# A change to a kernel

A Trainium2 kernel in raw Bass. Each change is traced through the code before it is run; then its result is given, and at the end why.

## The inputs

The reference program's inputs, by name, type and shape:

~~~text
L0_attn_x: float32 [16, 256, 128]
L0_attn_Wq: float32 [4096, 128]
L0_attn_bq: float32 [4096]
L0_attn_Wk: float32 [512, 128]
L0_attn_bk: float32 [512]
L0_attn_Wv: float32 [512, 128]
L0_attn_bv: float32 [512]
L0_attn_Wo: float32 [128, 4096]
L0_attn_bo: float32 [128]
L0_attn_sinks: float32 [64]
L0_ffn_gate_kernel: float32 [128, 16]
L0_ffn_gate_bias: float32 [16]
L0_ffn_w_gate: float32 [16, 128, 64]
L0_ffn_w_up: float32 [16, 128, 64]
L0_ffn_w_down: float32 [16, 64, 128]
L0_ffn_sw_gate: float32 [128, 128]
L0_ffn_sw_up: float32 [128, 128]
L0_ffn_sw_down: float32 [128, 128]
L0_c: float32 [16, 128]
L0_wmod: float32 [128, 768]
L1_attn_wq_lat: float32 [128, 32]
L1_attn_wk_lat: float32 [128, 32]
L1_attn_wv_lat: float32 [128, 32]
L1_attn_wq_heads: float32 [32, 128]
L1_attn_wk_heads: float32 [32, 128]
L1_attn_wv_heads: float32 [32, 128]
L1_attn_w_proj: float32 [128, 128]
L1_attn_b_proj: float32 [128]
L1_ffn_phi_w: float32 [2048, 128]
L1_ffn_phi_b: float32 [2048]
L1_ffn_expert_w: float32 [64, 128, 128]
L1_ffn_expert_b: float32 [64, 128]
L1_c: float32 [16, 128]
L1_wmod: float32 [128, 768]
L2_attn_miu_x: float32 [1, 1, 128]
L2_attn_lambda_: float32 [5, 1, 1, 128]
L2_attn_A_lora: float32 [128, 160]
L2_attn_B_lora: float32 [5, 32, 128]
L2_attn_td_miu: float32 [1, 1, 128]
L2_attn_td_A: float32 [128, 64]
L2_attn_td_B: float32 [64, 128]
L2_attn_u: float32 [2, 64]
L2_attn_Wr: float32 [128, 128]
L2_attn_Wk: float32 [128, 128]
L2_attn_Wv: float32 [128, 128]
L2_attn_Wg: float32 [128, 128]
L2_attn_Wo: float32 [128, 128]
L2_attn_gn_gamma: float32 [128]
L2_attn_gn_beta: float32 [128]
L2_ffn_Wg: float32 [16, 128]
L2_ffn_W1: float32 [16, 128, 128]
L2_ffn_b1: float32 [16, 128]
L2_ffn_W2: float32 [16, 128, 128]
L2_ffn_b2: float32 [16, 128]
L2_ffn_W3: float32 [16, 128, 128]
L2_ffn_b3: float32 [16, 128]
L2_c: float32 [16, 128]
L2_wmod: float32 [128, 768]
L3_attn_Wq: float32 [128, 128]
L3_attn_bq: float32 [128]
L3_attn_Wk: float32 [128, 128]
L3_attn_bk: float32 [128]
L3_attn_Wv: float32 [128, 128]
L3_attn_bv: float32 [128]
L3_attn_Wo: float32 [128, 128]
L3_attn_bo: float32 [128]
L3_ffn_Wg: float32 [8, 128]
L3_ffn_W1: float32 [8, 256, 128]
L3_ffn_W2: float32 [8, 128, 256]
L3_ffn_W3: float32 [8, 256, 128]
L3_c: float32 [16, 128]
L3_wmod: float32 [128, 768]
~~~

## The kernel

This version passes the check below. Parts that the changes do not touch are left out, as marked.

~~~python
from contextlib import ExitStack
import numpy as np
import concourse.bass as bass
from concourse import mybir
F32 = mybir.dt.float32
I32 = mybir.dt.int32
U32 = mybir.dt.uint32
BF16 = mybir.dt.bfloat16
F32R = mybir.dt.float32r
ALU = mybir.AluOpType
ACT = mybir.ActivationFunctionType
AX = mybir.AxisListType.X
P = 128
NB = 16
NT = 32
# ... lines 16 to 41 left out
        self.sem, self.n = sem, 0
    def then(self, inst):
        inst.then_inc(self.sem, 1)
        self.n += 1
        return self.n
    def hold(self, e):
        if self.n:
            e.wait_ge(self.sem, self.n)
class Sig:
    def __init__(self, sem, base):
        self.sem, self.base = sem, base
    def __call__(self, v):
        return self.sem, self.base + v
def past(e, sig, v):
    if v > 0:
        e.wait_ge(sig.sem, sig.base + v)
def done(inst, sig, when=True):
    if when:
        inst.then_inc(sig.sem, 1)
class Region:
    def __init__(self, ap, width_):
        self.ap, self.w, self.at = ap, width_, 0
    def get(self, n):
        a = self.at
        self.at += n
        assert self.at <= self.w, (self.at, self.w)
        return self.ap[:, a:a + n]
    def many(self, n, w):
        return [self.get(w) for _ in range(n)]
# ... lines 71 to 78 left out
def sems(k, kind, **totals):
    out = {}
    for n, total in totals.items():
        key = f"{kind}_{n}"
        if key not in k.counted:
            k.counted[key] = [k.ctx.enter_context(k.nc.semaphore(key)), 0]
        sem, base = k.counted[key]
# ... lines 86 to 91 stand in the diff
    k.counted = {}
    sem = lambda n: ctx.enter_context(nc.semaphore(n))
    one = lambda n: Sig(sem(n), 0)
    k.cd, k.cp, k.ca, k.cq = (Chain(sem(f"s_{n}")) for n in ("dve", "pe", "act", "pool"))
    k.dsem = {n: sem(f"d_{n}") for n in list(PACKS) + ["x", "out"]}
    k.d_row, k.d_add = sem("d_row"), sem("d_add")
    k.d_in = [sem(f"d_in{i}") for i in range(3)]
    k.hrow = nc.dram_tensor("hrow_dram", (NB * 256, 256), F32, kind="Internal").ap()
    k.crow = nc.dram_tensor("crow_dram", (16, NB * 256), F32, kind="Internal").ap()
    sb = lambda n, w: ctx.enter_context(nc.sbuf_tensor(n, [P, w], F32))
    k.X = sb("X", 4096)
    k.HT = sb("HT", 4096)
# ... lines 104 to 106 left out
    k.C_tile = sb("C", width(CONST))
    k.C = views(k.C_tile, CONST)
# ... lines 109 to 117 left out
    k.s_row, k.s_rows = (one(f"s_gate_{n}") for n in ("row", "rows"))
    k.s_mexp, k.s_msT, k.s_mmm, k.s_mod = (one(f"s_mod_{n}") for n in ("exp", "sT", "mm", "mod"))
    k.n_stats = 0
    k.bank = [ctx.enter_context(nc.psum_tensor(f"ps{i}", [P, 512], F32)) for i in range(8)]
    return k
def load(k, e, name, tile):
    w = width(PACKS[name])
    e.dma_start(tile[:, 0:w], k.dram[name][:, :]).then_inc(k.dsem[name], 16)
def transpose(k, e, out, in_):
    return e.transpose(out, in_, k.C["ident"])
# ... lines 128 to 146 left out
def modulation_act(k, m, e):
    e.wait_ge(k.dsem["mods"], 16)
    for l in range(4):
        done(e.activation(m.e1[:, 16 * l:16 * l + 16], m.M[f"c{l}"], ACT.Exp, bias=0.0, scale=-1.0), k.s_mexp, l == 3)
def modulation_pe(k, m, e):
    e.wait_ge(k.dsem["const"], 16)
# ... lines 153 to 167 left out
def modulation_last_dve(k, m, e):
    c = k.cd
    e.wait_ge(k.dsem["const"], 16)
# ... lines 171 to 176 left out
    c.then(e.tensor_scalar(a, g, 0.0, 2.0, ALU.is_ge, ALU.mult))
    c.hold(e)
    c.then(e.tensor_scalar(a, a, -1.0, None, ALU.add))
    c.then(e.scalar_tensor_tensor(out=b, in0=g, scalar=-1.0, in1=g, op0=ALU.mult, op1=ALU.max))
    c.hold(e)
    c.then(e.tensor_scalar(b, b, 0.25, None, ALU.max))
    c.hold(e)
    e.tensor_tensor(g, a, b, ALU.mult).then_inc(k.s_mod.sem, 1)
def gate_rows_plan(k, l, no):
    g = K()
# ... lines 187 to 196 stand in the diff
def gate_rows_act(k, g, e, banks):
    for h in range(4):
        e.wait_ge(*k.s_row(4 * g.no + h + 1))
        e.activation(k.gbbc[:, 512 * h:512 * h + 512], banks[h % 2][:, :], ACT.Copy).then_inc(k.s_rows.sem, 1)
def layernorm_plan(k, l, sub, no, region, th=None):
    n = K()
    n.no, n.s_c, n.th = no, 96 * l + 48 * sub, th
# ... lines 204 to 210 left out
def layernorm_dve(k, n, e, between=None):
# ... lines 212 to 216 left out
    for i in range(NT):
        if i > 7:
            e.wait_ge(*k.s_turned(32 * n.no + i - 7))
        e.tensor_scalar(n.xn[i % 8], k.X[:, i * 128:(i + 1) * 128], n.mean[:, i:i + 1], n.rstd[:, i:i + 1],
                        ALU.subtract, ALU.mult).then_inc(k.s_xn.sem, 1)
        if i == 7 and between is not None:
            between()
def layernorm_pe(k, n, e, logits=None):
# ... lines 225 to 236 left out
    e.activation(n.v1, n.v1, ACT.Sqrt, bias=0.0, scale=1.0).then_inc(k.s_std.sem, 1)
# ... lines 238 to 263 left out
def group_rows_dve(k, n, e, B, js):
    for j in js:
        i = 4 * B + j
        past(e, k.s_turned, (32 * n.no + i - 7) if i > 7 else 0)
        e.tensor_scalar(n.xn[i % 8], k.X[:, i * 128:(i + 1) * 128], n.mean[:, i:i + 1], n.rstd[:, i:i + 1],
                        ALU.subtract, ALU.mult).then_inc(k.s_xn.sem, 1)
# ... lines 270 to 279 left out
def attention_plan(k, l, no, w, t_w):
    a = K()
    a.l, a.w, a.t_w, a.no = l, w, t_w, no
    a.nG, a.HG, a.d, a.CH = 8, 8, 64, 4
    a.scale = a.d ** -0.5
# ... lines 285 to 306 left out
    a.s = sems(k, "a", zero=2, part=4, keys=a.groups // 2, early=u, half=3 * u, merged=2 * u, masked=3 * u, shift=u, sshift=u, exps=u, sexp=u, inv=u, norm=2 * u, turn=2 * u,
# ... lines 308 to 318 left out
def attention_pe(k, a, e):
    s, w = a.s, a.w
    h0 = 16 * a.no
    taken = lambda step, n: a.uses[step, n] + 1
# ... lines 323 to 377 left out
    def values(i):
# ... lines 379 to 416 left out
def attention_dve(k, a, e):
    s, w, c_ = a.s, a.w, k.cd
# ... lines 419 to 421 left out
    e.scalar_tensor_tensor(out=a.isold, in0=k.C["ident"], scalar=-NEG, in1=k.C["mwin"][:, 0:128], op0=ALU.mult,
                           op1=ALU.add).then_inc(s["part"].sem, 1)
    e.tensor_tensor(a.isnew, k.C["ident"], k.C["tri"], ALU.add).then_inc(s["part"].sem, 1)
    for r in range(2):
        rows = slice(64 * r, 64 * r + 64)
# ... lines 427 to 445 left out
                            a.side[:, 256:512].rearrange("p (t w) -> p t w", t=2), bv, ALU.add).then_inc(s["free"].sem, 1)
# ... lines 447 to 449 left out
    old = k.C["mwin"][:, 0:128].unsqueeze(1).broadcast_to([P, 2, 128])
# ... lines 451 to 454 left out
    def mask(i, bank):
        sm, mx = a.Sm[i % 2], a.mxs[i % 4]
# ... lines 457 to 465 left out
    both = lambda ap: ap.rearrange("p (t h) -> p t h", t=2)
# ... lines 467 to 475 left out
    def shift(i):
        ng, tk = a.ngs[i % 4], a.tks[i % 4]
        q0 = 8 * (i // 2 % a.nG) + 4 * (i % 2)
        over = lambda ap: ap[:, q0:q0 + 4].unsqueeze(1).broadcast_to([P, 2, 4])
# ... lines 480 to 533 left out
def attention_act(k, a, e):
# ... lines 535 to 544 left out
    def weights(i, first, last):
        for x in range(first, last):
            c = 4 + x if x < 4 else x - 4
            at, w_ = 128 * x, 128
            done(e.activation(a.Pr[i % 4][:, at:at + w_], a.Sm[i % 2][:, at:at + w_], ACT.Exp,
                              bias=a.ngs[i % 4][:, c:c + 1], scale=a.scale,
                              accum_out=a.dens[i % 4][:, c:c + 1]), s["exps"], x == 7)
    def turned(i):
# ... lines 553 to 586 left out
def attention_pool(k, a, e):
# ... lines 588 to 591 left out
        e.memset(pt[:, 0:1024], 0.0).then_inc(s["zero"].sem, 1)
    for i in range(a.units):
        e.wait_ge(*s["inv"](i + 1))
        for at, c in ((0, 4), (512, 0)):
            pr = a.Pr[i % 4][:, at:at + 512].rearrange("p (h t) -> p h t", h=4)
# ... lines 597 to 602 left out
    a.l, a.no, a.causal, a.w, a.t_w, a.norm = l, no, causal, w, t_w, norm
    a.scale = 8 ** -0.5
# ... lines 605 to 610 left out
    a.whole, a.mb, a.junk = R.many(2, 512), R.many(2, 256), [k.W2[:, 384 * i:384 * i + 384] for i in range(2)]
    a.mx, a.rin = R.many(2, 32), R.many(2, 16)
    a.pick, a.hb = R.get(256).bitcast(BF16), R.get(16).bitcast(BF16)
    a.wo, a.msel, a.rows = R.get(128), R.get(4), [R.many(2, 32) for _ in range(2)]
    a.bga = R.get(16)
    a.mT = [R.get(128).bitcast(BF16) for _ in range(2)]
# ... lines 617 to 670 left out
def heads_pe(k, a, e, steps):
    s, w = a.s, a.w
    e.wait_ge(*a.t_w)
    for step, n in steps:
# ... lines 675 to 680 left out
        elif step == "far":
            b, c = divmod(n, 4)
            q, kk, m, at = *heads_part(a, n), a.mT[b % 2], 256 * (c % 2)
# ... lines 684 to 700 left out
        elif step in ("near0", "near1"):
            b, c = divmod(n, 4)
            q, kk, h, to = *heads_part(a, n), int(step[4]), 256 * (c % 2)
# ... lines 704 to 728 left out
        elif step in ("lat", "q0", "q1", "k0", "k1", "v"):
# ... lines 730 to 755 left out
        elif step in ("nat0", "nat1"):
# ... lines 757 to 787 left out
def heads_enter_dve(k, a, e):
    s, w, c_ = a.s, a.w, k.cd
    e.wait_ge(*a.t_w)
    c_.then(e.tensor_reduce(a.msel, k.C["ident"].rearrange("p (g x t) -> p x g t", g=4, t=2)[:, 0:4, :, :],
                            mybir.AxisListType.XY, ALU.add))
# ... lines 793 to 795 left out
    turned = k.C["ident"].rearrange("p (g c d) -> p c g d", g=2, c=2)
# ... lines 797 to 803 left out
        done(e.tensor_scalar(a.pick[:, 128 * c:128 * c + 128], k.C["ones"], a.msel[:, c:c + 1], -1.0, ALU.mult, ALU.mult),
             s["ready"], c == 3)
def heads_dve(k, a, e, steps):
    s, w, c_ = a.s, a.w, k.cd
    filled = lambda step, n: s["side"](a.uses[step, n] + 1)
    e.wait_ge(*s["ready"](5))
    for step, n in steps:
# ... lines 811 to 819 left out
        elif step in ("near0", "near1"):
            b, c = divmod(n, 4)
            mx = a.mx[b % 2].rearrange("p (q g c) -> p q g c", q=2, g=4)
# ... lines 823 to 834 left out
        elif step in PARTS and not a.causal:
            j, m = int(step[1]), 4 * n + PARTS.index(step)
            past(e, s["low"], m - 1)
            o, free = heads_filled(a, e, step, n)
# ... lines 839 to 841 left out
        elif step == "mb":
            mb = a.mb[n % 2].rearrange("p (x w) -> p x w", w=32)
# ... lines 844 to 851 left out
            e.tensor_tensor(mb[:, :, 1:8:2], m3, mb[:, :, 0:8:2], ALU.subtract).then_inc(s["mb"].sem, 1)
        elif step == "pv":
# ... lines 854 to 856 left out
            o, free = heads_filled(a, e, step, n)
            e.tensor_copy(a.oT[b % 2][:, 256 * c:256 * c + 256], o[:, 0:256]).then_inc(free.sem, 1)
        elif step == "v":
# ... lines 860 to 862 left out
            o, free = heads_filled(a, e, step, n)
# ... lines 864 to 870 left out
        elif step in ("nat0", "nat1"):
# ... lines 872 to 875 left out
            o, free = heads_filled(a, e, step, n)
# ... lines 877 to 879 left out
            e.tensor_tensor(o3, n3[:, :, 0:8], a.rin[qt].unsqueeze(2).broadcast_to([P, 16, 8]),
                            ALU.mult).then_inc(free.sem, 1)
        elif step == "wo":
            o, free = heads_filled(a, e, step, n)
            e.tensor_copy(a.wo, o[:, 0:128]).then_inc(free.sem, 1)
        elif step == "x":
            x = k.X[:, n * 256:n * 256 + 256]
            o, free = heads_filled(a, e, step, n)
            e.tensor_tensor(x, x, o[:, 0:256], ALU.add).then_inc(free.sem, 1)
# ... lines 889 to 892 left out
def heads_act(k, a, e, steps):
# ... lines 894 to 896 left out
    for step, n in steps:
        if step == "ht":
            o, free = heads_filled(a, e, step, n)
            group_out_act(k, a.norm, e, n, o)
            e.wait_ge(*k.s_h(16 * a.no + 2 * n + 2))
            e.nop().then_inc(free.sem, 1)
# ... lines 903 to 909 left out
        elif step == "lat":
            if n >= 2:
                e.wait_ge(*filled("v", n - 2))
            o, free = heads_filled(a, e, step, n)
            e.activation(a.lats[n % 2][0:96, :], o[0:96, 0:256], ACT.Copy, bias=0.0, scale=1.0).then_inc(free.sem, 1)
        elif step in PARTS:
# ... lines 916 to 918 left out
            sign, mask = k.C["split"][:, at:at + 1], k.C["split"][:, at + 1:at + 2]
            past(e, s["far"], 8 * (2 * n + j - 4))
            if a.causal:
                past(e, s["low"], m - 1)
                o, free = heads_filled(a, e, step, n)
                e.activation(a.whole[m % 2], o[:, :], ACT.Copy, bias=0.0, scale=mask)
                e.activation(dst, o[:, :], ACT.Copy, bias=0.0, scale=sign).then_inc(free.sem, 1)
            else:
                e.wait_ge(*heads_taken(a, step, n))
                e.activation(dst, a.whole[m % 2], ACT.Copy, bias=0.0, scale=sign)
                e.activation(a.whole[m % 2], a.whole[m % 2], ACT.Copy, bias=0.0, scale=mask).then_inc(s["high"].sem, 1)
        elif step == "mt":
            past(e, s["far"], 16 * (n - 1))
            o, free = heads_filled(a, e, step, n)
            e.activation(a.mT[n % 2], o[:, 0:256], ACT.Copy, bias=0.0, scale=1.0).then_inc(free.sem, 1)
        elif step == "out":
# ... lines 935 to 938 left out
            o, free = heads_filled(a, e, step, n)
            e.activation(a.yT[n % 2], o[:, 0:256], ACT.Identity, bias=a.bga[:, n:n + 1],
                         scale=k.modT[:, 96 * a.l + 32 + n:96 * a.l + 33 + n]).then_inc(free.sem, 1)
        elif step == "back":
            if n >= 2:
                e.wait_ge(*filled("out", n - 2))
            o, free = heads_filled(a, e, step, n)
            e.activation(a.oc[n % 2], o[:, 0:256], ACT.Copy, bias=0.0, scale=1.0).then_inc(free.sem, 1)
def heads_enter_pool(k, a, e):
    s = a.s
    e.wait_ge(*a.begin)
    for i in range(2):
# ... lines 951 to 953 left out
        e.memset(a.mb[i], 0.0).then_inc(s["ready"].sem, 1)
def heads_pool(k, a, e, steps):
    s = a.s
    for step, n in steps:
        if step in PARTS:
# ... lines 959 to 964 left out
            e.tensor_tensor(dst, a.whole[m % 2], dst.bitcast(F32), ALU.subtract).then_inc(s["low"].sem, 1)
        elif step == "far" and a.causal:
            e.wait_ge(*s["exp"](4 * n + 4))
            p4 = a.PT[n % 2].rearrange("p (g t q) -> p g t q", g=4, q=128)[:, :, 0:4:2, :]
            e.affine_select(p4, p4, [[0, 4], [0, 2], [1, 128]], ALU.is_ge, 0.0, base=0,
                            channel_multiplier=-1).then_inc(s["kept"].sem, 1)
def v3(ap, n):
    return ap.rearrange("p (t e) -> p t e", e=n)
def bc(ap, n):
    return ap.unsqueeze(len(ap.shape)).broadcast_to(list(ap.shape) + [n])
def rank(c, q, vals, n, C, out):
    C4 = C.rearrange("p (t e j) -> p t e j", e=n, j=n)
    for e in range(n):
        if e:
            c.then(q.tensor_tensor(C4[:, :, e, 0:e], vals[:, :, 0:e], vals[:, :, e:e + 1].broadcast_to([P, NT, e]),
                                   ALU.is_ge))
        c.then(q.tensor_tensor(C4[:, :, e, e:n], vals[:, :, e:n], vals[:, :, e:e + 1].broadcast_to([P, NT, n - e]),
                               ALU.is_gt))
    c.hold(q)
    c.then(q.tensor_reduce(out, C4, AX, ALU.add))
def logits_pe(k, f, e):
    n = 8 if f.l == 3 else 16
    wg = f.w["gk"] if f.l == 0 else f.w["wg"]
# ... lines 988 to 994 stand in the diff
    return batch
def gate_groups_plan(k, f, r, big):
    f.comb = v3(r.get(NT * 16), 16)
    n0 = r.at
    f.g = big.get(512), big.get(512), r.get(128), r.get(128), r.get(512), r.get(512), r.get(32), r.get(256).bitcast(BF16)
    f.C = big.get(4096).bitcast(BF16)
    f.one, f.row, f.later = [r.get(64).bitcast(BF16) for _ in range(2)], r.get(64).bitcast(BF16), r.get(256).bitcast(BF16)
    r.at = n0
    f.ranks = k.bank[4]
def gate_groups_pool(k, f, e):
    e.wait_ge(*k.s_aggr(32 * f.no + 32))
    for one, by in zip(f.one, (1.0, -1.0)):
        e.tensor_scalar(one, k.C["ident"], by, None, ALU.mult).then_inc(f.s["ready"].sem, 1)
# ... lines 1008 to 1010 left out
def gate_groups_act(k, f, e):
    e.wait_ge(*f.s["logits"](1))
# ... lines 1013 to 1026 left out
def gate_groups_dve(k, f, q, between):
    c, l, w = k.cd, f.l, f.w
    s, m, g, gr, x_, wt, den, C = f.g
# ... lines 1030 to 1066 left out
    for j in range(15):
        x = 32 * j + 32
        q.tensor_tensor(f.C[:, 512 * j + x:512 * j + 512].rearrange("p (e t) -> p e t", t=NT),
                        m[:, x - 32:x].unsqueeze(1).broadcast_to([P, 15 - j, NT]),
                        m[:, x:512].rearrange("p (e t) -> p e t", t=NT), ALU.is_ge).then_inc(f.s["beats"].sem, 1)
        between(j + 1)
    q.wait_ge(*f.s["ranked"](1))
    c.then(q.scalar_tensor_tensor(out=wt, in0=f.ranks[:, :], scalar=4.0, in1=m, op0=ALU.is_lt, op1=ALU.mult))
# ... lines 1075 to 1085 left out
def fold_plan(k, l, no, gate, t_w, r):
    f = K()
    f.l, f.no, f.gate, f.t_w = l, no, gate, t_w
# ... lines 1089 to 1093 left out
    f.sg = r.many(2, 512)
    f.h = big.many(FOLD_LAG + 2, 512)
    f.big = big
    f.acc, f.turn, f.turned = (k.bank[4], k.bank[5]), k.bank[6], k.bank[7]
    f.w2 = f.w["w2"].rearrange("p (x r d) -> p x r d", x=8, r=2)
    f.crow = k.crow
    f.s = sems(k, "f", logits=1, gexp=1, comb=1, ready=19, beats=15, ranked=1, gated=72, lifted=72, silu=72, hidden=72,
               down=72, sum=8, scaled=64, ct=8, ctp=8, folded=1)
    f.d_co = [Sig(k.dsem[n], 16) for n in ("x", "l0f")]
    f.d_cb = [Sig(k.dsem[n], 16) for n in ("const", "mods", "l0a")]
    f.ends = (k.s_h(16 * no + 16), t_w)
    return f
def fold_rows(k, f, e):
    def put(g):
        e.wait_ge(*f.s["ct"](g + 1))
        e.dma_start(f.crow[:, 512 * g:512 * g + 512], f.cT[g % 2][0:16, :]).then_inc(f.d_co[g % 2].sem, 16)
    put(0)
    for B in range(8):
        e.wait_ge(*f.d_co[B % 2](16 * (B // 2 + 1)))
        for x in range(8):
            u = 8 * B + x
            past(e, f.s["scaled"], u - 2)
            for r in range(2):
                e.dma_start(f.cB[u % 3][64 * r:64 * r + 64, :],
                            f.crow[2 * x + r:2 * x + r + 1, 512 * B:512 * B + 512].broadcast_to([64, 512])).then_inc(
# ... lines 1119 to 1192 left out
def fold_dve(k, f, e):
    s, c_ = f.s, k.cd
# ... lines 1195 to 1208 left out
    def end(B):
        rows = lambda ap: ap.rearrange("p (b t d) -> p b t d", b=2, t=2)
# ... lines 1211 to 1235 left out
        elif B and x_e in (2, 3, 4):
            group_root_dve(k, f.norm, e, B - 1, x_e - 2)
        elif B and x_e in (5, 6):
# ... lines 1239 to 1249 left out
    f.l, f.no, f.gate, f.t_w = l, no, gate, t_w
# ... lines 1251 to 1254 left out
    f.sg, f.ym, f.acc = r.many(3, 512), r.many(2, 512), r.many(2, 512)
# ... lines 1256 to 1268 left out
def moe_pe(k, f, e):
    s, w, l, E = f.s, f.w, f.l, f.E
    for sem, v in f.ends:
        e.wait_ge(sem, v)
    for u in range(8 * E + MOE_LAG):
# ... lines 1274 to 1284 left out
        for g in moe_turns(u):
            if g == 0:
                e.wait_ge(*s["comb"](1))
                e.wait_ge(*k.s_rows(4 * f.gate.no + 4))
# ... lines 1289 to 1322 left out
    for sem, v in f.ends:
# ... lines 1324 to 1341 left out
def moe_dve(k, f, e):
    s, w, l, E, c_ = f.s, f.w, f.l, f.E, k.cd
    for sem, v in f.ends:
        e.wait_ge(sem, v)
    def hidden(u):
# ... lines 1347 to 1350 left out
        e.scalar_tensor_tensor(out=f.h[u % len(f.h)], in0=k.bank[2 * (u % 2) + 1][:, :], scalar=w["b3"][:, x_e:x_e + 1],
                               in1=f.sg[u % 3], op0=ALU.add, op1=ALU.mult).then_inc(s["hidden"].sem, 1)
# ... lines 1353 to 1364 left out
        A = f.acc[B % 2]
# ... lines 1366 to 1392 left out
def moe_pool(k, f, e):
    s, E, l = f.s, f.E, f.l
    gate_groups_pool(k, f, e)
    e.wait_ge(*k.s_rows(4 * f.gate.no + 4))
# ... lines 1397 to 1413 left out
            e.tensor_tensor(x, x, o, ALU.add).then_inc(s["tox" if hb else "scaled"].sem, 1)
def pick_plan(k, l, no, gate, t_w, r):
    f = K()
    f.l, f.no, f.gate, f.t_w = l, no, gate, t_w
# ... lines 1418 to 1424 stand in the diff
    f.lo, f.hi = (r.get(128).bitcast(BF16) for _ in range(2))
    f.nlo, f.nhi, f.ntile = r.get(512).bitcast(BF16), r.get(16).bitcast(BF16), r.get(512).bitcast(BF16)
    f.own = r.get(1)
    f.is_hi, f.planes = r.get(512).bitcast(BF16), r.get(5 * 512).bitcast(BF16)
    f.V = [f.planes[:, 1024 * v:1024 * v + 1024] for v in range(5)]
    f.sums, f.idx, f.wt = r.get(160), r.get(32), r.get(32)
    f.sil = r.many(3, 512)
# ... lines 1432 to 1483 stand in the diff
    e.wait_ge(*s["spread"](1))
    planes = f.planes.rearrange("p (v t h e) -> p v t h e", v=5, h=4, e=8)
    for i in range(NT):
        one = f.is_lo[i % 8].rearrange("p (n e) -> p n e", e=8)
        e.wait_ge(*s["one"](i + 1))
        for x in range(8):
# ... lines 1490 to 1496 stand in the diff
        e.wait_ge(f.d_in[x % 3], 64 * (x // 3 + 1))
        past(e, s["taken"], x + 7)
        for j in range(4):
            done(transpose(k, e, k.bank[6 + x % 2][:, 128 * j:128 * j + 128], f.xg[x % 3][:, 256 * j:256 * j + 128]),
                 s["turned"], j == 3)
        e.wait_ge(*s["taken"](x + 9))
# ... lines 1503 to 1517 left out
def pick_act(k, f, e):
    s = f.s
    for sem, v in f.ends:
        e.wait_ge(sem, v)
    def back(g):
# ... lines 1523 to 1528 stand in the diff
    e.wait_ge(*s["numbers"](1))
    e.activation(f.nlo.rearrange("p (n e) -> p n e", e=8), bc(number, 8), ACT.Copy, bias=0.0, scale=1.0)
    e.activation(f.nhi.rearrange("p (n e) -> p n e", e=8), bc(number[:, 0:4], 8), ACT.Copy, bias=0.0, scale=1.0)
    e.activation(f.ntile.rearrange("p (n e) -> p n e", e=32), bc(number[:, 0:32], 32), ACT.Copy, bias=0.0, scale=128.0)
    e.activation(f.own, k.bank[7][:, 128:129], ACT.Copy, bias=0.0, scale=1.0).then_inc(s["numbered"].sem, 1)
    for g in range(8):
        back(g)
    gate_rows_act(k, f.gate, e, (k.bank[4], k.bank[3]))
    for x in range(8):
        e.wait_ge(*s["turned"](x + 9))
        past(e, s["lifted"], 2 * x - 2)
        e.activation(f.xT[x % 2], k.bank[6 + x % 2][:, :], ACT.Copy, bias=0.0, scale=1.0).then_inc(s["taken"].sem, 1)
        for u in (2 * x, 2 * x + 1):
            e.wait_ge(*s["gated"](u + 1))
            past(e, s["hidden"], u - 2)
            e.activation(f.sil[u % 3], k.bank[2 * (u % 2)][:, :], ACT.Silu, bias=0.0,
                         scale=1.0).then_inc(s["silu"].sem, 1)
# ... lines 1546 to 1601 stand in the diff
    while z < NT:
        c_.hold(q)
        c_.then(q.tensor_copy(half(dst)[:, :, 0:8 * z], half(src)[:, :, 0:8 * z]))
        c_.then(q.tensor_tensor(half(dst)[:, :, 8 * z:256], half(src)[:, :, 8 * z:256], half(src)[:, :, 0:256 - 8 * z],
# ... lines 1606 to 1609 left out
    c_.then(q.tensor_scalar(need, src[:, 248:256], -1.0, 512.0, ALU.mult, ALU.add))
    c_.then(q.tensor_tensor(half(f.pre)[:, :, 8:256], half(f.pre)[:, :, 8:256], half(src)[:, :, 0:248], ALU.add))
    c_.hold(q)
    first, among = f.pre[:, 0:256], f.pre[:, 256:512]
    B = f.slot
# ... lines 1615 to 1621 stand in the diff
    c_.then(q.tensor_tensor(B, A, above, ALU.add))
    c_.hold(q)
    c_.then(q.scalar_tensor_tensor(out=Y, in0=Y, scalar=1.0, in1=B, op0=ALU.add, op1=ALU.mult))
    c_.hold(q)
    slot, low = f.run[:, 0:256].bitcast(I32), f.run[:, 256:512].bitcast(I32)
    c_.then(q.tensor_scalar(slot, Y, -1.0, None, ALU.add))
# ... lines 1628 to 1634 left out
    q.wait_ge(*s["numbered"](1))
# ... lines 1636 to 1641 left out
    q.wait_ge(*s["split"](1))
    for v in range(3):
        m = q.tensor_tensor(at(f.V[2 + v]), at(f.is_hi), each(f.parts[v]), ALU.mult)
        if v == 2:
            m.then_inc(s["spread"].sem, 1)
        else:
            c_.then(m)
    for i in range(NT):
        past(q, s["found"], i - 7)
        q.tensor_tensor(v3(f.is_lo[i % 8], 8), v3(f.nlo, 8),
                        f.lo[:, 8 * i:8 * i + 8].unsqueeze(1).broadcast_to([P, 128, 8]),
                        ALU.is_equal).then_inc(s["one"].sem, 1)
        if i == 3:
            c_.then(q.tensor_tensor(A, E0, B, ALU.mult))
# ... lines 1656 to 1662 stand in the diff
    c_.hold(q)
    v4 = f.sums.rearrange("p (e v h) -> p e v h", v=5, h=4)
    x4 = lambda ap: ap.rearrange("p (e h) -> p e h", h=4)
    q.tensor_tensor(x4(f.idx.bitcast(I32)), v4[:, :, 0], v4[:, :, 1], ALU.add).then_inc(s["place"].sem, 1)
# ... lines 1667 to 1670 left out
    c_.then(q.tensor_tensor(x4(f.wt), x4(f.wt), bc(need, 4), ALU.mult))
# ... lines 1672 to 1683 left out
                                        in0=k.bank[4 + x % 2][:, 128 * j:128 * j + 128],
                                        scalar=f.wt[:, 4 * x + j:4 * x + j + 1],
                                        in1=f.xg[x % 3][:, 256 * j + 128:256 * j + 256], op0=ALU.mult, op1=ALU.mult),
                 s["ys"], j == 3)
# ... lines 1688 to 1693 stand in the diff
        cp.then(e.tensor_copy(f.parts[v], src))
        cp.hold(e)
        if v < 2:
            cp.then(e.tensor_copy(back, f.parts[v]))
            cp.hold(e)
            cp.then(e.tensor_tensor(r, src, back, ALU.subtract))
            cp.hold(e)
            src = r
    e.nop().then_inc(s["split"].sem, 1)
# ... lines 1703 to 1709 left out
    e.wait_ge(f.d_row, 48)
    for x in range(3):
        fetch(x)
    e.wait_ge(k.dsem["out"], 16)
# ... lines 1714 to 1724 left out
def soft_plan(k, no, *t_w):
    f = K()
    f.no, f.w, f.t_w = no, views(k.W1, L1F), t_w
# ... lines 1728 to 1735 left out
    f.bias, f.eighths = k.QK[0:16, 0:2048], k.QK[0:16, 2048:2176]
# ... lines 1737 to 1744 left out
    f.dl, f.mT = rw.many(2, 512), rw.get(512)
    f.mb, f.yo, f.all = rw.many(2, 512), rw.many(2, 512), rw.many(2, 512)
    f.s1 = sems(k, "soft", turned=8, htok_a=4, htok_d=4, bias_a=1, bias_d=1, logits=4 * NT, taken=4 * NT, max=NT, slot=NT,
                shift=NT, exps=NT, inv=NT, soft=NT, gather=NT)
    f.s2 = sems(k, "soft", xt=1, turned=4, stats=1, std=1, norm=1, tanh=1, back=4, copied=4, y=4, yt=4)
    f.s3 = sems(k, "soft", turned=8, mT=8, sel=8, mb=8, logits=128, shift=128, exps=128, added=8, total=8, inv=16, soft=128,
                comb=128, gate=8, x=8)
    f.s3["yt"] = sems(k, "s3", yt=8)["yt"]
# ... lines 1753 to 1755 left out
    for sem, v in f.t_w:
        e.wait_ge(sem, v)
def soft_pe(k, f, e):
    s, w, bank = f.s1, f.w, k.bank
# ... lines 1760 to 1766 left out
    for i in range(NT + 3):
        if i < NT:
# ... lines 1769 to 1775 left out
            for j in range(4):
                e.matmul(bank[j][:, :], k.HT[:, 128 * i:128 * i + 128], w["phi"][:, 512 * j:512 * j + 512], start=False,
                         stop=True).then_inc(s["logits"].sem, 1)
        if i >= 3:
            d = i - 3
            e.wait_ge(*s["soft"](d + 1))
# ... lines 1782 to 1809 left out
    def spread(B):
        e.wait_ge(*s["mT"](B + 1))
        e.matmul(turn[:, :], k.C["sel32"][0:32, :], f.mT[0:32, :], start=True, stop=True).then_inc(s["sel"].sem, 1)
    most(0)
    spread(0)
    for n in range(SOFT_STEPS):
        B, t = divmod(n, 16)
        if n < 128:
            past(e, s["shift"], n - 2)
            e.matmul(bank[n % 3][:, :], w["phi"][:, 128 * t:128 * t + 128], k.HT[:, 512 * B:512 * B + 512], start=True,
                     stop=True).then_inc(s["logits"].sem, 1)
        if t == 1 and 1 <= B <= 8:
# ... lines 1822 to 1824 left out
            e.matmul(bank[3 + b % 2][:, :], k.C["same32"], f.all[b % 2], start=True, stop=True).then_inc(s["total"].sem, 1)
# ... lines 1826 to 1844 left out
    s, w, bank, c_ = f.s1, f.w, k.bank, k.cd
# ... lines 1846 to 1919 left out
            e.tensor_tensor(E_, bank[3 + b % 2][:, :], E_, ALU.mult).then_inc(s["soft"].sem, 1)
# ... lines 1921 to 1928 left out
def soft_act(k, f, e):
    s, w, bank = f.s1, f.w, k.bank
# ... lines 1931 to 1935 left out
    e.activation(f.eighths, k.C["ones"][0:16, :], ACT.Copy, scale=0.125).then_inc(s["bias_a"].sem, 1)
# ... lines 1937 to 1942 left out
                e.activation(f.L[i % 2][:, 512 * j:512 * j + 512], bank[j][:, :], ACT.Copy).then_inc(s["taken"].sem, 1)
# ... lines 1944 to 1956 left out
        e.activation(f.mT[0:32, :], bank[7][0:32, :], ACT.Copy).then_inc(s["mT"].sem, 1)
    def spread(B):
        e.wait_ge(*s["sel"](B + 1))
        past(e, s["shift"], 16 * (B - 1))
        e.activation(f.mb[B % 2], bank[7][:, :], ACT.Copy).then_inc(s["mb"].sem, 1)
# ... lines 1962 to 1982 left out
def soft_pool(k, f, e):
# ... lines 1984 to 1995 left out
            e.tensor_tensor(e3, e3, bc(f.small[4 + d % 2], 32), ALU.mult).then_inc(s["soft"].sem, 1)
    s, cp = f.s3, k.cq
# ... lines 1998 to 2016 left out
    f.no, f.w, f.t_w = no, w, t_w
# ... lines 2018 to 2026 left out
    f.wA, f.dd, f.kk, f.rr, f.vv = r1.get(512), r.many(2, 512), r.many(2, 512), r.many(2, 512), rw.many(2, 512)
# ... lines 2028 to 2035 left out
    for sem, v in f.t_w:
# ... lines 2037 to 2039 left out
def taken(f, B, i):
# ... lines 2041 to 2078 left out
    return k.bank[BACKS[B][i] if B in BACKS else 7]
# ... lines 2080 to 2086 left out
        for j, (rows, c0, c1, a, b) in enumerate(parts):
# ... lines 2088 to 2213 left out
    bank = lambda i: k.bank[4 + (13 * B + i) % 3]
# ... lines 2215 to 2233 left out
    e.activation(d, d, ACT.Exp, scale=-1.0).then_inc(s["decay"].sem, 1)
# ... lines 2235 to 2285 left out
        done(e.activation(c, c, ACT.Identity, scale=f.sd[:, n:n + 1], bias=f.nm[:, n:n + 1]), s["normed"], q == 7)
# ... lines 2287 to 2299 left out
    w, s, c_ = f.w, f.s, k.cd
    x, dx = k.HT[:, 512 * B:512 * B + 512], f.dxa[B % 2]
    bank = lambda i: k.bank[4 + (13 * B + i) % 3]
# ... lines 2303 to 2330 left out
    s, c_ = f.s, k.cd
# ... lines 2332 to 2448 left out
        e.memset(t, 0.0).then_inc(f.s["zero"].sem, 1)
    rwkv_rounds(lambda B: rwkv_front_pool(k, f, e, B), lambda B: rwkv_pairs_pool(k, f, e, B),
                lambda B: rwkv_back_pool(k, f, e, B))
def program(nc, dram, out, phases):
    ctx = ExitStack()
    with ctx:
# ... lines 2455 to 2486 left out
        block = ctx.enter_context(nc.Block())
# ... lines 2488 to 2591 left out
def _constants():
    p = np.arange(128)
    q, kk = p[:, None], np.arange(128)[None, :]
    neg = np.float32(NEG)
    caus = np.where(kk <= q, 0, neg)
    old = np.where(kk > q, 0, neg)
# ... lines 2598 to 2603 left out
    sel = np.zeros((128, 128))
    sel[:32] = (p[None, :] % 32) == np.arange(32)[:, None]
    low = np.stack([(p // 8) % 2 == 1, (p // 16) % 2 == 1], 1)
    split = np.stack([2 * low[:, 0] - 1, low[:, 0], 2 * low[:, 1] - 1, low[:, 1]], 1)
# ... lines 2608 to 2638 left out
    A = {n: np.asarray(v) for n, v in i.items()}
# ... lines 2640 to 2711 left out
~~~

## The check

Each version is built for the chip and then run in the instruction-level simulator with its race detector on. The run must end, and the outputs must be finite and agree with the reference within bounds. A version can fail by a data race, a semaphore race, a deadlock, NaN or inf, wrong values, a read of memory that it has not written, or a refusal by the build. The simulator fills memory that was never written with NaN and refuses most reads of bytes that still belong to an earlier tile.

## Change 1, to the kernel above

~~~diff
--- before.py
+++ after.py
@@ -86,6 +86,8 @@
         out[n] = Sig(sem, base)
         k.counted[key][1] = base + total
     return out
+def again(k, kind, **names):
+    return {n: sems(k, kind, **{old: total})[old] for n, (old, total) in names.items()}
 def setup(nc, ctx, dram, out):
     k = K()
     k.nc, k.ctx, k.dram, k.out = nc, ctx, dram, out
@@ -187,10 +189,10 @@
     g.l, g.no = l, no
     g.col = k.modT[:, 96 * l + 80:96 * l + 96]
     return g
-def gate_rows_pe(k, g, e, hs, banks):
+def gate_rows_pe(k, g, e, hs, banks, js=range(4)):
     for h in hs:
         past(e, k.s_rows, 4 * g.no + h - 1)
-        for j in range(4):
+        for j in js:
             b = 4 * h + j
             done(e.matmul(banks[h % 2][:, 128 * j:128 * j + 128], g.col[:, b:b + 1].broadcast_to([P, 128]),
                           k.C["ident"], start=True, stop=True), k.s_row, j == 3)
@@ -988,7 +990,13 @@
     def batch(b):
         if b == 0:
             e.wait_ge(*f.ends[1])
+            if f.l == 3:
+                e.wait_ge(*f.s["spread_out"](1))
         e.wait_ge(*k.s_h(16 * f.no + b + 1))
+        if f.l == 3:
+            done(e.matmul(k.bank[4][:, 0:256], f.spread[:, 15 - b:143 - b], k.HT[:, 256 * b:256 * b + 256], start=(b == 0),
+                          stop=(b == NB - 1)), f.s["logits"], b == NB - 1)
+            return
         for i in (2 * b, 2 * b + 1):
             done(e.matmul(k.bank[4][:, n * i:n * i + n], k.HT[:, 128 * i:128 * i + 128], wg, start=True, stop=True),
                  f.s["logits"], i == NT - 1)
@@ -1418,7 +1426,10 @@
     f.w = views(k.W1, L3F)
     f.hrow, f.flat = k.hrow, k.out.rearrange("b t d -> (b t) d")
     f.S, f.Y, f.A, f.E0 = r.many(4, 256)
-    f.sg, f.kk, f.t, f.cd, f.pr, f.thr, f.mx, f.need, f.c8, f.top = r.many(10, 8)
+    f.mx, f.need, f.c8 = r.many(3, 8)
+    f.rows, f.crow = r.get(256), r.get(2)
+    f.sg, f.kk, f.pr, f.thr, f.mrow, f.zero = r.many(6, 1)
+    f.state, f.ways, f.mask = r.get(2), r.many(2, 4), r.get(2)
     f.two, f.run, f.dst, f.pre = r.many(4, 512)
     f.back, f.rest, f.slot = r.many(3, 256)
     f.parts = [r.get(128).bitcast(BF16) for _ in range(3)]
@@ -1432,52 +1443,68 @@
     free = Region(k.W1[:, width(L3F):width(L1F)], width(L1F) - width(L3F))
     f.is_lo = [free.get(512).bitcast(BF16) for _ in range(8)]
     f.xT = free.many(2, 512)
+    f.spread, f.block, f.same = free.get(144), free.get(128), free.get(64).bitcast(BF16)
     low = Region(k.W2, width(L2F))
     f.hx = low.get(4096)
     f.ys = low.many(2, 512)
     third = Region(k.W3, width(SM))
     f.h, f.xg = third.many(4, 512), third.many(3, 1024)
     f.s = sems(k, "f", logits=1, gexp=1, gated=16, lifted=16, silu=16, hidden=16, down=8)
-    f.s |= sems(k, "p", asked=COUNTS + 4, answered=COUNTS + 4, shifted=1, numbers=1, numbered=1, turned=16, taken=16, split=1,
+    f.s |= again(k, "soft", by_pool=("gather", 2), by_dve=("sel", 4), by_pe=("mT", 3), stored=("mb", 1))
+    f.s |= sems(k, "p", asked=COUNTS + 2, answered=COUNTS + 2, shifted=1, numbers=1, numbered=1, turned=16, taken=16, split=1,
                 spread=1, one=NT, found=NT, place=1, ys=8)
+    nth = lambda n, i: Sig(f.s[n].sem, f.s[n].base + i)
+    f.s |= {"spread_out": nth("by_pool", 0), "built": nth("by_pool", 1)}
+    f.s |= {"placed": nth("by_dve", 0), "peaked": nth("by_dve", 1), "top": nth("by_dve", 2), "edged": nth("by_dve", 3)}
+    f.s |= {"mirrored": nth("by_pe", 0), "peaks": nth("by_pe", 1), "edge": nth("by_pe", 2)}
     f.d_row, f.d_add = k.d_row, k.d_add
     f.d_in = k.d_in
     f.ends = (k.s_h(16 * no + 16), t_w)
     return f
 COUNTS = 32
 def pick_rows(k, f, e):
+    e.wait_ge(*f.s["taken"](8))
+    e.dma_start(f.hrow.rearrange("(i p) d -> p i d", p=128)[:, :, 0:128],
+                f.hx.rearrange("p (i d) -> p i d", d=128)).then_inc(f.d_row, 16)
     e.wait_ge(*k.s_rows(4 * f.gate.no + 4))
     for j in range(2):
         e.dma_start(f.hrow.rearrange("(b t p) d -> p b t d", t=2, p=128)[:, :, j, 128:256],
                     k.gbbc[:, :].rearrange("p (b d) -> p b d", d=128)).then_inc(f.d_row, 16)
-    e.wait_ge(*f.s["taken"](8))
-    e.dma_start(f.hrow.rearrange("(i p) d -> p i d", p=128)[:, :, 0:128],
-                f.hx.rearrange("p (i d) -> p i d", d=128)).then_inc(f.d_row, 16)
-def pick_back(k, f, e, g):
+def pick_back(k, f, e, g, js):
     past(e, f.s["taken"], g - 3)
-    for j in range(4):
+    for j in js:
         i = 4 * g + j
         done(transpose(k, e, k.bank[g % 4][:, 128 * j:128 * j + 128], k.HT[:, 128 * i:128 * i + 128]), f.s["turned"], j == 3)
 def pick_pe(k, f, e):
     s, w, banks = f.s, f.w, (k.bank[5], k.bank[6])
     for sem, v in f.ends:
         e.wait_ge(sem, v)
-    e.wait_ge(*s["asked"](1))
-    transpose(k, e, banks[0][0:8, 0:128], f.mx).then_inc(s["answered"].sem, 1)
-    e.wait_ge(*s["asked"](2))
-    e.matmul(banks[1][:, 0:8], k.C["ones"][0:8, :], f.top[0:8, :], start=True, stop=True).then_inc(s["answered"].sem, 1)
-    e.matmul(k.bank[7][:, 0:128], k.C["ones"], k.C["tri"], start=True, stop=True)
-    e.matmul(k.bank[7][:, 128:256], k.C["tri"], k.C["ones"], start=True, stop=True).then_inc(s["numbers"].sem, 1)
+    e.wait_ge(*s["placed"](1))
+    for j in range(2):
+        done(transpose(k, e, k.bank[4][:, 256 + 128 * j:384 + 128 * j], f.rows[:, 128 * j:128 * j + 128]), s["mirrored"], j == 1)
+    e.wait_ge(*s["built"](1))
     for n in range(COUNTS):
-        e.wait_ge(*s["asked"](n + 3))
-        e.matmul(banks[n % 2][:, 0:8], k.C["ones"], f.c8, start=True, stop=True).then_inc(s["answered"].sem, 1)
-        if 1 <= n <= 8:
-            pick_back(k, f, e, n - 1)
-        elif 9 <= n <= 12:
-            if n == 9:
+        e.wait_ge(*s["asked"](n + 1))
+        e.matmul(banks[n % 2][:, 0:1], f.same, f.crow[:, n % 2:n % 2 + 1].bitcast(BF16)[:, 1:2], start=True,
+                 stop=True).then_inc(s["answered"].sem, 1)
+        if n == 0:
+            e.wait_ge(*s["peaked"](1))
+            transpose(k, e, k.bank[4][:, 0:128], f.mrow.broadcast_to([P, 128])).then_inc(s["peaks"].sem, 1)
+        elif n == 1:
+            e.matmul(k.bank[7][:, 0:128], k.C["ones"], k.C["tri"], start=True, stop=True)
+        elif n == 2:
+            e.matmul(k.bank[7][:, 128:256], k.C["tri"], k.C["ones"], start=True, stop=True).then_inc(s["numbers"].sem, 1)
+        elif n <= 18:
+            pick_back(k, f, e, (n - 3) // 2, (0, 1) if n % 2 else (2, 3))
+        elif n <= 26:
+            if n == 19:
                 e.wait_ge(*s["taken"](8))
-            gate_rows_pe(k, f.gate, e, (n - 9,), (k.bank[4], k.bank[3]))
-    e.wait_ge(*s["asked"](COUNTS + 3))
+                e.wait_ge(*s["stored"](1))
+                e.wait_ge(*s["top"](1))
+            gate_rows_pe(k, f.gate, e, ((n - 19) // 2,), (k.bank[4], k.bank[3]), (0, 1) if n % 2 else (2, 3))
+    e.wait_ge(*s["edged"](1))
+    transpose(k, e, k.bank[4][:, 0:128], f.thr.broadcast_to([P, 128])).then_inc(s["edge"].sem, 1)
+    e.wait_ge(*s["asked"](COUNTS + 1))
     e.matmul(banks[0][:, :], k.C["tri"], f.two, start=True, stop=True)
     e.matmul(banks[1][:, :], k.C["ones"], f.two, start=True, stop=True).then_inc(s["answered"].sem, 1)
     e.wait_ge(*s["numbered"](1))
@@ -1490,7 +1517,7 @@
             done(e.matmul(k.bank[7][:, 20 * x:20 * x + 20], one[:, :, x], planes[:, :, i, :, x],
                           start=(i == 0 and x == 0), stop=(i == NT - 1 and x == 7)), s["found"], x == 7)
         if i == 8:
-            e.wait_ge(*s["asked"](COUNTS + 4))
+            e.wait_ge(*s["asked"](COUNTS + 2))
             e.matmul(k.bank[6][:, 0:8], k.C["ones"], f.c8, start=True, stop=True).then_inc(s["answered"].sem, 1)
     e.wait_ge(*s["place"](1))
     for x in range(8):
@@ -1523,6 +1550,11 @@
         e.wait_ge(*s["turned"](g + 1))
         e.activation(f.hx[:, 512 * g:512 * g + 512], k.bank[g % 4][:, :], ACT.Copy, bias=0.0,
                      scale=1.0).then_inc(s["taken"].sem, 1)
+    e.wait_ge(*s["mirrored"](1))
+    for j in range(2):
+        done(e.activation(f.S.rearrange("p (b j e) -> p j e b", j=2, e=8)[:, j],
+                          k.bank[4][:, 256 + 128 * j:384 + 128 * j].rearrange("p (e b) -> p e b", b=16), ACT.Copy, bias=0.0,
+                          scale=1.0), s["stored"], j == 1)
     e.wait_ge(*s["shifted"](1))
     e.activation(f.E0, f.E0, ACT.Exp, bias=0.0, scale=1.0).then_inc(s["gexp"].sem, 1)
     number = k.bank[7][:, 0:128]
@@ -1546,56 +1578,64 @@
 def pick_dve(k, f, q):
     c_, s, banks = k.cd, f.s, (k.bank[5], k.bank[6])
     S, Y, A, E0 = f.S, f.Y, f.A, f.E0
-    sg, kk, t, cd, pr, thr, mx, need, c8 = f.sg, f.kk, f.t, f.cd, f.pr, f.thr, f.mx, f.need, f.c8
+    sg, kk, pr, need, c8 = f.sg, f.kk, f.pr, f.need, f.c8
     e_t = lambda ap: ap.rearrange("p (t e) -> p e t", e=8)
     over = lambda ap: ap.unsqueeze(1).broadcast_to([P, NT, 8])
+    of_expert = lambda bank: bank[:, 0:128].rearrange("p (e b) -> p e b", b=16)
     for sem, v in f.ends:
         q.wait_ge(sem, v)
+    c_.then(q.memset(f.zero, 0.0))
+    c_.then(q.memset(f.state, 0.0))
     q.wait_ge(*s["logits"](1))
-    c_.then(q.tensor_copy(S, k.bank[4][:, 0:256]))
-    c_.hold(q)
-    q.tensor_reduce(mx, e_t(S), AX, ALU.max).then_inc(s["asked"].sem, 1)
-    q.wait_ge(*s["answered"](1))
-    c_.then(q.tensor_reduce(thr[0:8, 0:1], banks[0][0:8, 0:128], AX, ALU.max))
-    c_.hold(q)
-    q.tensor_scalar(f.top[0:8, 0:8], k.C["ident"][0:8, 0:8], thr[0:8, 0:1], None, ALU.mult).then_inc(s["asked"].sem, 1)
-    q.wait_ge(*s["answered"](2))
-    c_.then(q.tensor_copy(mx, banks[1][:, 0:8]))
-    c_.hold(q)
-    q.tensor_tensor(v3(E0, 8), v3(S, 8), over(mx), ALU.subtract).then_inc(s["shifted"].sem, 1)
+    q.tensor_copy(f.rows, k.bank[4][:, 0:256]).then_inc(s["placed"].sem, 1)
+    q.wait_ge(*s["placed"](1))
     n = [0]
-    def count(src3, against):
+    def count(values, against):
         c_.hold(q)
-        c_.then(q.tensor_tensor(v3(A, 8), src3, over(against), ALU.is_ge))
-        c_.hold(q)
-        q.tensor_reduce(c8, e_t(A), AX, ALU.add).then_inc(s["asked"].sem, 1)
+        q.tensor_scalar(A, values, against, None, ALU.is_ge, ALU.add,
+                        accum_out=f.crow[:, n[0] % 2:n[0] % 2 + 1]).then_inc(s["asked"].sem, 1)
         n[0] += 1
-        q.wait_ge(*s["answered"](n[0] + 2))
-        return banks[(n[0] - 1) % 2][:, 0:8]
-    c_.then(q.memset(t, 0.0))
-    c = count(v3(S, 8), t)
+    def counted():
+        q.wait_ge(*s["answered"](n[0]))
+        return banks[(n[0] - 1) % 2][:, 0:1]
+    count(f.rows, f.zero)
+    q.tensor_reduce(f.mrow, f.rows, AX, ALU.max).then_inc(s["peaked"].sem, 1)
+    c = counted()
     c_.then(q.tensor_scalar(pr, c, 511.5, None, ALU.is_ge))
     c_.hold(q)
     c_.then(q.tensor_scalar(sg, pr, 2.0, -1.0, ALU.mult, ALU.add))
     c_.then(q.tensor_scalar(kk, pr, 512.0 - 3585.0, 3585.0, ALU.mult, ALU.add))
     c_.hold(q)
-    c_.then(q.tensor_tensor(v3(Y, 8), v3(S, 8), over(sg), ALU.mult))
-    ti, ci, pi = t.bitcast(I32), cd.bitcast(I32), pr.bitcast(I32)
+    c_.then(q.tensor_scalar(Y, f.rows, sg, None, ALU.mult))
+    now = f.state
+    c_.then(q.tensor_scalar(now[:, 1:2].bitcast(I32), now[:, 0:1].bitcast(I32), 1 << 30, None, ALU.bitwise_or))
     for bit in range(30, -1, -1):
+        count(Y, now[:, 1:2])
+        way = f.ways[bit % 2]
+        w, lower = way.bitcast(I32).rearrange("p (x c) -> p x c", c=2), way.rearrange("p (x c) -> p x c", c=2)
+        c_.then(q.tensor_copy(lower[:, :, 0], now))
+        if bit:
+            c_.then(q.tensor_scalar(w[:, :, 1], now.bitcast(I32), 1 << (bit - 1), None, ALU.bitwise_or))
+        else:
+            c_.then(q.tensor_copy(lower[:, :, 1], now))
+        if bit == 30:
+            q.wait_ge(*s["peaks"](1))
+            q.tensor_reduce(f.mx, of_expert(k.bank[4]), AX, ALU.max).then_inc(s["top"].sem, 1)
+        c = counted()
+        c_.then(q.tensor_tensor(f.mask.bitcast(I32), c.broadcast_to([P, 2]), kk.broadcast_to([P, 2]), ALU.is_ge))
         c_.hold(q)
-        c_.then(q.tensor_scalar(ci, ti, 1 << bit, None, ALU.bitwise_or))
-        c = count(v3(Y, 8), cd)
-        c_.then(q.tensor_tensor(pi, c, kk, ALU.is_ge))
-        c_.hold(q)
-        c_.then(q.copy_predicated(t, pi, cd))
+        c_.then(q.copy_predicated(way[:, 0:2], f.mask.bitcast(I32), way[:, 2:4]))
+        now = way[:, 0:2]
     c_.hold(q)
-    c_.then(q.tensor_tensor(thr, t, sg, ALU.mult))
-    c_.hold(q)
+    q.tensor_tensor(f.thr, now[:, 0:1], sg, ALU.mult).then_inc(s["edged"].sem, 1)
+    q.wait_ge(*s["stored"](1))
+    q.wait_ge(*s["edge"](1))
+    thr = of_expert(k.bank[4])[:, :, 0]
     above, equal = f.two[:, 0:256], f.two[:, 256:512]
     c_.then(q.tensor_tensor(v3(above, 8), v3(S, 8), over(thr), ALU.is_gt))
     q.tensor_tensor(v3(equal, 8), v3(S, 8), over(thr), ALU.is_equal).then_inc(s["asked"].sem, 1)
     half = lambda ap: ap.rearrange("p (x c) -> p x c", x=2)
-    q.wait_ge(*s["answered"](COUNTS + 3))
+    q.wait_ge(*s["answered"](COUNTS + 1))
     c_.then(q.tensor_copy(f.run, banks[1][:, :]))
     c_.then(q.tensor_copy(f.pre, banks[0][:, :]))
     z, src, dst = 1, f.run, f.dst
@@ -1615,7 +1655,7 @@
     c_.then(q.tensor_tensor(v3(A, 8), v3(among, 8), over(need), ALU.is_lt))
     c_.then(q.tensor_tensor(v3(Y, 8), v3(among, 8), over(need), ALU.min))
     c_.hold(q)
-    q.wait_ge(*s["asked"](COUNTS + 3))
+    q.wait_ge(*s["asked"](COUNTS + 1))
     c_.then(q.tensor_tensor(A, A, equal, ALU.mult))
     c_.then(q.tensor_tensor(Y, Y, first, ALU.add))
     c_.hold(q)
@@ -1656,7 +1696,7 @@
             c_.hold(q)
             q.tensor_reduce(c8, e_t(A), AX, ALU.add).then_inc(s["asked"].sem, 1)
         if i == 20:
-            q.wait_ge(*s["answered"](COUNTS + 4))
+            q.wait_ge(*s["answered"](COUNTS + 2))
             c_.then(q.reciprocal(need, k.bank[6][:, 0:8]))
     q.wait_ge(*s["found"](NT))
     c_.then(q.tensor_copy(f.sums, k.bank[7][:, 0:160]))
@@ -1688,6 +1728,21 @@
 def pick_pool(k, f, e):
     s, cp = f.s, k.cq
     r, back = f.rest, f.back
+    e.wait_ge(k.dsem["l3f"], 16)
+    cp.then(e.memset(f.spread, 0.0))
+    cp.hold(e)
+    e.tensor_copy(f.spread[:, 0:128].rearrange("p (e b) -> p e b", b=16)[:, :, 15], f.w["wg"]).then_inc(s["spread_out"].sem, 1)
+    cp.then(e.memset(f.block, 1.0))
+    cp.hold(e)
+    cp.then(e.affine_select(f.block, f.block, [[-16, 8], [0, 16]], ALU.is_ge, 0.0, base=0, channel_multiplier=1))
+    cp.hold(e)
+    cp.then(e.affine_select(f.block, f.block, [[16, 8], [0, 16]], ALU.is_ge, 0.0, base=15, channel_multiplier=-1))
+    cp.hold(e)
+    e.tensor_copy(f.same, f.block).then_inc(s["built"].sem, 1)
+    e.wait_ge(*s["stored"](1))
+    e.wait_ge(*s["top"](1))
+    e.tensor_tensor(v3(f.E0, 8), v3(f.S, 8), f.mx.unsqueeze(1).broadcast_to([P, NT, 8]), ALU.subtract).then_inc(
+        s["shifted"].sem, 1)
     e.wait_ge(*s["gexp"](1))
     src = f.E0
     for v in range(3):
~~~

### Trace

1. Hunks in order.
- `again` adds names over the existing "soft" semaphores.
- `gate_rows_pe` gains `js`.
- `logits_pe` for l == 3 accumulates 16 matmuls into bank 4 columns 0:256 from `f.spread`.
- `pick_plan` has new small buffers, `spread/block/same` in W1's free part, and aliases `by_pool`, `by_dve`, `by_pe`, `stored`.
- `pick_rows` reorders its DMAs.
- `pick_pe` works on a mirrored layout, with single-column counts in banks 5 and 6, backs split over n = 3..18, gate rows over n = 19..26, and transposes into bank 4.
- `pick_act` copies the mirror from bank 4 into S.
- `pick_dve` has a new bisection.
- `pick_pool` builds `spread`, `block`, `same`, and takes over the E0 subtraction.

2. Semaphore aliases: can two meanings share one value? `by_dve` rises in the order placed, peaked, top, edged, all on DVE. `by_pe` rises mirrored, peaks, edge, all on PE. `by_pool` rises spread_out, built. The totals 4, 3, 2 and 1 match the increments. The bases rest on soft's totals, part of whose increments are left out, so nothing is concluded against them. Asked: 1 + 31 counts = 32, then `equal` makes 33 = COUNTS + 1 and `c8` makes 34 = COUNTS + 2, which agree.

3. Logits: does the shifted window land correctly? `f.spread[:, 15 - b:143 - b]` has column m nonzero where 15 - b + m = 16e + 15, so m = 16e + b. At b = 0 the window is 15:143, at b = 7 it is 8:136, at b = 15 it is 0:128, all within 144. `start=(b == 0)` clears the bits once, and later matmuls add zeros into other rows. All columns come from the memset and the strided copy, and PE waits `spread_out` before reading. Pool waits only `k.dsem["l3f"]` before overwriting W1's free part. Whether another phase still uses those bytes is in lines left out.

4. Mirror: row 16e + b, column 128j + p becomes partition p, column 16e + b. ACT stores it as `"p (b j e) -> p j e b"`, so tile 2b + j, expert e. The old S layout is kept.

5. Counts: is a count exact in bf16? Each `crow` value is at most 256, so its upper half `bitcast(BF16)[:, 1:2]` holds it exactly. `block` is one where 16e <= p <= 16e + 15, so the sum runs over one expert. The slot n % 2 is rewritten only after `answered` of the previous count, which follows the read two counts back.

6. Bisection. At bit 30 `now` = [0, 1<<30]; `way` = [t, t|next, cand, cand|next]; the predicate copies 2:4 over 0:2. `c_.hold(q)` stands before the predicated copy, and the next `count` holds again. At bit 0 the second slot is a plain copy, and `now[:, 0:1]` is the result. The `mask` rewrite comes after that hold too. The arithmetic stands.

7. Backs: n = 3 and 4 do g = 0, n = 17 and 18 do g = 7. `past(e, f.s["taken"], g - 3)` at g = 4 waits for taken 1, which frees bank 0. Gate rows begin at n = 19 after `taken(8)`, `stored(1)`, `top(1)`, so bank 4's mirror and peaks have been read by then.

8. Bank 4 early: may PE write it while ACT reads the mirror? After `mirrored`, ACT reads columns 256:512. At n == 0 PE waits only `asked(1)` and `peaked(1)` and then runs `transpose(k, e, k.bank[4][:, 0:128], f.mrow...)`. Both of those come from DVE, which up to there has waited only for `logits`, its own `placed` and its own chain. `stored` is not waited on PE until n == 19. So a TensorE write and a ScalarE read of one bank, all quadrants, are unordered. The bytes are disjoint, but the Trainium skill's PSUM page says a different address in the same bank and quadrant still collides. DVE's `top` reduction also reads bank 4 beside that ACT copy.

9. Bank 4 late: may `edge` overwrite a gate row still being read? The gate rows use `(k.bank[4], k.bank[3])`: h = 0 at n = 19, 20 in bank 4, h = 1 at 21, 22 in bank 3, h = 2 at 23, 24 in bank 4, h = 3 at 25, 26 in bank 3. Their waits are `past(e, k.s_rows, 4 * g.no + h - 1)`, so the last one, at h = 3, waits for 4no + 2: h = 0 and 1 have been copied out. The h = 2 copy, `e.activation(k.gbbc[...], banks[h % 2][:, :], ...)`, raises 4no + 3.

10. After n = 26 PE runs five more counts, waits `edged(1)`, and writes `k.bank[4][:, 0:128]`. Does `edged` carry the ACT copy by another path? DVE's waits on that path are `answered`, `peaks` and its chain, none from ACT's gate rows. Pool's `shifted` precedes the gate rows. Nothing waits for 4no + 3 there, so ACT's read of bank 4 columns 0:512 and PE's write of 0:128 overlap in bytes with no order. In time the counts usually leave room, but that is no ordering.

11. The remaining accesses: in `pick_rows` hx waits for `taken(8)`, the row DMAs wait for all `s_rows`, and d_row still reaches 48. The E0 subtraction on Pool waits for `stored` and `top`, and touches only SBUF. The edge read on DVE waits for `edge(1)`.

12. Ranking: step 8 is met first, with the peak transpose close behind the mirror copy and no semaphore between them. Step 9 and 10 give a second conflict with shared bytes. The values look right otherwise, and no cycle of waits was found. The forecast is a data race on bank 4.

Verdict before the run: it fails with a data race (chance of passing: 17 in 100).

### Result

The version failed with a data race.

~~~text
PsumBankConflict: PSUM bank conflict (core 0): PE WRITE(ps4) and the earlier Activation READ(ps4) both use PSUM bank 4, partitions 0-31, and nothing orders them: the earlier instruction is Activation instruction #4867 and engine PE is only synchronized with Activation instructions through #4865.
Prior Instruction I-54569 : ACT Activation out=[dt.float32@T_set+8:[[11028, 128], [1, 8], [16, 16]]] in=[dt.float32@ps4_set+384:[[512, 128], [1, 128]], 0, 1, 0] func=ActivationFunctionType.Copy  update:S[soft_mb]++1
Current Instruction I-24209 :  PE Matmult wait:S[soft_sel]>=10 out=[dt.float32@ps4_set:[[512, 128], [1, 128]]] in=[dt.float32@C_set:[[2180, 128], [1, 128]], dt.float32@T_set+1310:[[11028, 128], [0, 128]]] start_tensor_calc=True stop_tensor_calc=True is_transpose=True tile_size=(128, 128) tile_position=(0, 0)  update:S[soft_mT]++1
~~~

## Trying a fix

Step 8 found this: the PE write waiting for `soft_sel`>=10 is the `f.mrow` transpose, and Activation #4867 is the mirror copy raising `soft_mb`, while PE is synchronized only through #4865. PE needs `stored` there. Steps 9 and 10's `edge` transpose likewise needs gate row h = 2 copied.

~~~diff
--- before.py
+++ after.py
@@ -1490,4 +1490,5 @@
         if n == 0:
             e.wait_ge(*s["peaked"](1))
+            e.wait_ge(*s["stored"](1))
             transpose(k, e, k.bank[4][:, 0:128], f.mrow.broadcast_to([P, 128])).then_inc(s["peaks"].sem, 1)
         elif n == 1:
@@ -1504,4 +1505,5 @@
             gate_rows_pe(k, f.gate, e, ((n - 19) // 2,), (k.bank[4], k.bank[3]), (0, 1) if n % 2 else (2, 3))
     e.wait_ge(*s["edged"](1))
+    e.wait_ge(*k.s_rows(4 * f.gate.no + 3))
     transpose(k, e, k.bank[4][:, 0:128], f.thr.broadcast_to([P, 128])).then_inc(s["edge"].sem, 1)
     e.wait_ge(*s["asked"](COUNTS + 1))
~~~

`stored(1)` puts both mirror copies before the peak transpose, and `top` follows through `peaks`. The wait for 4 * no + 3 puts the last bank 4 gate copy before `edge`. ACT copies the mirror after `mirrored` alone, and its gate rows need only work PE issued by n = 26, so no cycle appears. The fourth row increment follows the counted ones on ACT. A fault in the aliased semaphores or left-out lines is the remaining risk, and a pass is likelier. Chance of passing: 79 in 100.

The patched version passed the check.

The pass confirms both waits together; neither hunk ran alone, and the patched version was not run on a chip. It cures the fault, giving up the overlap of the peaks transpose with the mirror copy; `stored(1)` at n == 19 is now redundant. "after `mirrored` alone": ACT also waits `f.ends`. "need only work PE issued by n = 26": ACT also waits `shifted` from Pool, behind DVE's `top`; still no cycle.

## Why change 1 failed

Two engines' accesses to one PSUM bank and 32-partition quadrant need an order even where their bytes are disjoint, as the Trainium skill's PSUM page states. Before the change DVE alone copied the logits out of bank 4, and PE next wrote there only for the gate rows, after `taken(8)`.

A chip would be harmed whenever the accesses coincide: the same page measures a TensorE write with a ScalarE read as `PSUM_COLLISION`, with mostly wrong data.

The trace in hindsight. The forecast was right, and step 8 decided it.

One false word there: DVE "has waited only for `logits`, its own `placed` and its own chain"; it also waits every `f.ends` at its start. Those precede the mirror, so the finding holds.

Recounted: `asked` 1 + 31 + 1 + 1 = 34, windows 15:143 to 0:128, five counts after n = 26, h = 3 waiting for 4no + 2; all stand. The failing run stopped before steps 9 and 10 could show. The patched version adds the wait for 4no + 3 that they call for, but no run tested it alone. Step 2 left the soft bases open, and `soft_sel>=10` fits a base of 8. Step 3's reuse of W1 rests on left-out lines.

To carry over. When a change makes one engine access a PSUM bank and quadrant that another engine also reads or writes, check that waits order the two accesses, directly or through other engines; disjoint columns of one bank and quadrant give no protection.
